# A change to a kernel

A Trainium2 kernel in raw Bass. Each change is traced through the code before it is run; then its result is given, and at the end why.

## The inputs

From the reference program:

~~~python
kernel_name = 'mk_gnn_preln_d2_gnn_r16_192b42'
~~~

The reference program's inputs, by name, type and shape:

~~~text
x: float32 [3125, 256]
src: int32 [100000]
dst: int32 [100000]
edge_attr_64: float32 [100000, 64]
edge_type_16: int32 [100000]
L0_gnn_W1: float32 [320, 256]
L0_gnn_b1: float32 [256]
L0_gnn_W2: float32 [256, 256]
L0_gnn_b2: float32 [256]
L0_gnn_Wg: float32 [320, 256]
L0_gnn_bg: float32 [256]
L0_gnn_gamma: float32 [256]
L0_gnn_beta: float32 [256]
L1_gnn_Wf: float32 [16, 256, 256]
L1_gnn_Wb: float32 [16, 256, 256]
L1_gnn_loop_weight: float32 [256, 256]
L1_gnn_forward_bias: float32 [256]
L1_gnn_backward_bias: float32 [256]
L1_gnn_self_bias: float32 [256]
~~~

## The kernel

This version passes the check below. Parts that the changes do not touch are left out, as marked.

~~~python
import concourse.bass as bass
from concourse import mybir
from contextlib import ExitStack
F32 = mybir.dt.float32
F32R = mybir.dt.float32r
I32 = mybir.dt.int32
ALU = mybir.AluOpType
ACT = mybir.ActivationFunctionType
AX = mybir.AxisListType
RMAX = bass.bass_isa.ReduceOp.max
P = 128
NODES, H, DE, RELS = 3125, 256, 64, 16
# ... lines 13 to 16 left out
J = 4
SE = J * P
ST = -(-EDGES // SE)
COLS = ST * J
HK = H // P
AW = H + 2
# ... lines 23 to 26 left out
GB = 5
# ... lines 28 to 36 left out
RR = COLS // RG
RP = ST // RG
GS = 4
# ... lines 40 to 50 stand in the diff
    proj = [nc.dram_tensor(f"proj{d}", (RELS * NPAD, H), F32, kind="Internal").ap() for d in range(2)]
    sorted1 = nc.dram_tensor("sorted1", (P, COLS), F32, kind="Internal").ap()
    sorted2 = nc.dram_tensor("sorted2", (P, COLS), F32, kind="Internal").ap()
    ctx = ExitStack()
    with ctx:
        def sb(name, shape, dt=F32):
            return ctx.enter_context(nc.sbuf_tensor(name, shape, dt))
# ... lines 58 to 61 left out
        res = sb("res", [P, NB, H])
        acc = sb("acc", [P, NB, AW])
        stats = sb("stats", [P, NB, 6])
        mv = sb("mv", [P, NB, 2])
        rstd = sb("rstd", [P, NB])
        nmr = sb("nmr", [P, NB])
        inv = sb("inv", [P, NB])
        eps_t = sb("eps_t", [P, 1])
        ones_c = sb("ones_c", [P, 1])
        ws = sb("ws", [P, 2, 2, 2 * H], F32R)
        w2s = ws[:, 0, :, :].rearrange("p c (k f) -> p c k f", k=HK)
        wbs = ws[:, 1, :, :]
        bias_k = sb("bias_k", [P, 2, H], F32R)
        ones_k = sb("ones_k", [P, P], F32R)
# ... lines 76 to 83 stand in the diff
        dst_f = sb("dst_f", [P, COLS])
        src_f = sb("src_f", [P, COLS])
        row_src = sb("row_src", [P, COLS], I32)
        src_t = sb("src_t", [P, COLS], I32)
        key = sb("key", [P, COLS])
        srt = sb("srt", [P, COLS])
        row_dst = sb("row_dst", [P, COLS], I32)
        tops = sb("tops", [P, 8 * S2])
        win = [sb(f"win{k}", [1, ST], I32) for k in range(2)]
        slot = sb("slot", [P, GS, J], I32)
        gslot = sb("gslot", [P, 2 * RF, J], I32)
        gslot2 = sb("gslot2", [P, RS, J], I32)
        onehot = sb("onehot", [P, 3, J, P])
        fa = sb("fa", [P, 10240])
        pbuf = fa[:, 0:4096].rearrange("p (a j f) -> p a j f", a=2, j=J)
        gate = fa[:, 4096:6144].rearrange("p (a j f) -> p a j f", a=2, j=J)
        ea = fa[:, 8192:8192 + SE].rearrange("p (a e) -> p a e", a=2)
# ... lines 101 to 104 left out
        w2raw = fa[:, 7232:7744]
        wtop = fa[:, 9216:10240].rearrange("p (k f) -> p k f", k=HK)
        bias_raw = fa[0:2, 6144:6144 + 2 * H].rearrange("p (d f) -> p d f", d=2)
# ... lines 108 to 115 stand in the diff
        wraw = fa[:, 8192:10240].rearrange("p (a k r f) -> p a k r f", a=2, k=HK, r=2)
        wred = fa[:, 6800:6800 + 2 * ST].rearrange("p (a s) -> p a s", a=2)
        ohf = onehot[:, :, :, :].rearrange("p a j n -> p a (j n)")
        wex = [t.rearrange("p (a s) -> p a s", a=2) for t in (ohf[0:1, 1, 0:2 * ST], fa[0:1, 7624:7624 + 2 * ST])]
        wall = [t.rearrange("p (a s) -> p a s", a=2) for t in (ohf[:, 2, 0:2 * ST], fa[:, 7232:7232 + 2 * ST])]
        hr = sb("hr", [P, 16896], F32R)
# ... lines 122 to 124 left out
        msg_all = hr[:, 5120:5120 + 4 * J * AW].rearrange("p (a c j f) -> p a c j f", a=2, c=2, j=J)
        msg_counts = hr[:, 5120:5120 + 4 * J * AW].bitcast(F32).rearrange("p (a c j f) -> p a c j f", a=2, c=2, j=J)[:, :, 0, :, H:AW]
        msg = msg_all[:, :, :, :, 0:H]
        onehot0 = hr[:, 9248:9248 + 3 * SE].rearrange("p (a j n) -> p a j n", a=3, j=J)
        hT = hr[:, 0:12800].rearrange("p (c k n) -> p c k n", c=2, k=HK)
        wsp = hr[:, 12800:16896].rearrange("p (a c k f) -> p a c k f", a=2, c=2, k=HK)
# ... lines 131 to 133 left out
        raw2 = hr[:, 0:RS * J * AW].bitcast(F32).rearrange("p (a j f) -> p a j f", a=RS, j=J)
        onehot2 = [fa[:, c:c + 2 * SE].rearrange("p (j n) -> p j n", j=J) for c in (8192, 9216, 4224, 5248, 2064, 3096)]
        further_onehot = fa[:, 6272:6272 + SE].rearrange("p (j n) -> p j n", j=J)
        PARTS = ((1, 0), (0, 1), (0, 0))
        pu = pb("pu", [P, HK, SE])
# ... lines 139 to 146 stand in the diff
        s_memset = sem("s_memset")
        s_x = [sem(f"s_xin{k}") for k in range(2)]
        s_wt = sem("s_wt")
# ... lines 150 to 188 left out
        s_gath = [[sem(f"s_gath{k}_{h}") for h in range((2, RF, RS)[k])] for k in range(3)]
# ... lines 190 to 199 left out
        s_mlo = sem("s_mlo")
        s_oh = [sem(f"s_oh{k}") for k in range(3)]
        s_agg = [sem(f"s_agg{k}") for k in range(3)]
        s_add = [sem(f"s_add{k}") for k in range(3)]
        s_xoh = [sem(f"s_xoh{k}") for k in range(3)]
        s_xadd = [sem(f"s_xadd{k}") for k in range(3)]
        s_ones = sem("s_ones")
        s_rows2 = sem("s_rows2")
        s_xagg = [sem(f"s_xagg{k}") for k in range(3)]
        s_self = sem("s_self")
        s_sb = sem("s_sb")
# ... lines 211 to 214 left out
        s_pev = [sem(f"s_pev{k}") for k in range(5)]
# ... lines 216 to 221 left out
        def past(s, n):
            return not isinstance(s, int) or s >= n
        def group(g):
            return range(GB * g, GB * (g + 1))
        def turned(k, b):
            bank = (pa[:, 0, 0:H], pa[:, 1, 0:H], pc[:, 2, :])[b % (3 if k else 2)]
            return bank.rearrange("p (k n) -> p k n", k=HK)
        def evacuate(eng, copy, q, b):
            n = b % 5
            eng.wait_ge(s_proj, NB * q + b + 1)
            if b >= 5:
# ... lines 233 to 239 stand in the diff
            with eng.Fori(0, ST // 2 - 1) as i:
                yield 2 * i + 2, 0, i + 1
                yield 2 * i + 3, 1, i + 1
        def windows_of(eng, k, s, n):
            _, words = nc.values_load_multi_w_load_instructions(
                win[k][0:1, bass.ds(s, n)], engines=(eng.engine,), min_val=0, max_val=(1 << 24) - 1,
                skip_runtime_bounds_check_because="the program packs them")
            return [(bounded(eng, w & 31), bounded(eng, (w >> 5) & 31), (w >> 10) & 0x3FFF) for w in words]
        def bounded(eng, v):
            return eng.snap(nc.s_assert_within(v, 0, NB - 1, skip_runtime_bounds_check_because="they are blocks' numbers"))
        def quads(eng):
            for n in range(GS):
                yield n, n, 0
            with eng.Fori(1, ST // GS) as i:
                for n in range(GS):
                    yield GS * i + n, n, i
        def sixteens(eng):
            def sixteen(i):
                for m in range(2 * RF):
                    yield 2 * RF * i + GS + m, (GS + m) % RF, 2 * i + (GS + m) // RF, (GS + m) % (2 * RF)
# ... lines 260 to 262 left out
            with eng.Fori(1, (ST - GS) // (2 * RF) - 1) as i:
                yield from sixteen(i)
            yield from sixteen((ST - GS) // (2 * RF) - 1)
        def twelves(eng):
            def twelve(i):
                for m in range(RS):
                    yield RS * i + GS + m, (GS + m) % RS, i + (GS + m) // RS
# ... lines 270 to 272 left out
            with eng.Fori(1, (ST - GS) // RS - 1) as i:
# ... lines 274 to 276 left out
        def _(sp):
# ... lines 278 to 288 left out
            for s, par, pair in supertiles(sp):
                if past(s, 2):
                    sp.wait_ge(s_eal, s - 1)
                sp.dma_start(ea[:, par, :], ea_t[bass.ds(s, 1), :, :].rearrange("o d e -> (o d) e")).then_inc(s_ea[par], 16)
            wv = Wrel.rearrange("(q r) (k p) f -> q p k r f", r=2, p=P)
            pv = [proj[d].rearrange("(q r b p) f -> q p b r f", r=2, b=NB, p=P) for d in range(2)]
            def load_weights(q, par):
                for kk in range(HK):
                    sp.dma_start(wraw[:, par, kk, :, :],
                                 wv[bass.ds(q, 1), :, kk, :, :].rearrange("q p r f -> (q p) r f")).then_inc(s_wrel[par], 16)
            def store_projections(q, d):
                for b in range(NB):
                    n = b % 5
                    sp.wait_ge(s_pev[n], 5 * q + b // 5 + 1)
                    sp.dma_start(pv[d][bass.ds(q - d * (NQ // 2), 1), :, b, :, :].rearrange("q p r f -> (q p) r f"),
                                 pstage[n]).then_inc(s_pst[n], 16)
# ... lines 305 to 314 left out
            sp.wait_ge(s_add[0], ST)
# ... lines 316 to 324 left out
            with sp.Fori(NQ // 4, NQ // 4 + 2) as i:
# ... lines 326 to 333 left out
            with sp.Fori(NQ // 4 + 2, NQ // 2 - 1) as i:
# ... lines 335 to 345 left out
        def _(pool):
            nc.gpsimd.iota(slot_iota, pattern=[[1, P]], base=0, channel_multiplier=0)
            nc.gpsimd.iota(slot_base, pattern=[[P, NB]], base=0, channel_multiplier=0)
            nc.gpsimd.memset(ident[:, :], 0.0).then_inc(s_pool, 1)
            pool.wait_ge(s_pool, 1)
            nc.gpsimd.affine_select(out=ident[:, :], in_=ident[:, :], compare_op=ALU.not_equal, fill=1.0,
                                    base=0, pattern=[[-1, P]], channel_multiplier=1).then_inc(s_memset, 1)
            def reduce_windows(k):
# ... lines 354 to 359 stand in the diff
            reduce_windows(0)
            for k in range(TS):
                pool.wait_ge(s_tabst[k], 16 * -(-(NB - k) // TS))
            pool.wait_ge(s_idx, 48)
            nc.gpsimd.tensor_copy(slot[:, 0:2, :].rearrange("p a j -> p (a j)"), src_t[:, 0:2 * J]).then_inc(s_plan, 1)
            pool.wait_ge(s_ready, 1)
            def gather_nodes(s, n):
                if past(s, 2):
                    pool.wait_ge(s_u, s - 1)
                    pool.wait_ge(s_gsum, s - 1)
                pool.wait_ge(s_plan, s if past(s, 2) else 1)
                pool.sem_inc(s_go, 1)
                for j in range(J):
                    if j == J // 2 and past(s, 3):
                        pool.wait_ge(s_msg, s - 2)
                        pool.sem_inc(s_go, 1)
                    pool.indirect_dma_start(pbuf[:, n % 2, j, :], None, ptab[:, :],
                                            bass.IndirectOffsetOnAxis(ap=slot[:, n, j:j + 1], axis=0)
                                            ).then_inc(s_gath[0][n % 2], 16)
                    if not isinstance(s, int) or s + 2 < ST:
                        of = s + 2 if isinstance(s, int) else pool.snap(nc.s_assert_within(s + 2, 0, ST - 1, skip_runtime_bounds_check_because="the last are left out"))
                        last = nc.gpsimd.tensor_copy(slot[:, (n + 2) % GS, j:j + 1], src_t[:, bass.ds(J * of + j, 1)])
# ... lines 382 to 385 left out
            with pool.Fori(1, ST // GS - 1) as i:
# ... lines 387 to 391 left out
            def copy_index(slots, at, j, rows, s, done):
                s = s if isinstance(s, int) else pool.snap(nc.s_assert_within(s, 0, ST - 1, skip_runtime_bounds_check_because="the last are left out"))
                last = nc.gpsimd.tensor_copy(slots[:, at, j:j + 1], rows[:, bass.ds(J * s + j, 1)])
                if j == J - 1:
                    last.then_inc(done, 1)
            def ends(s, ahead):
                return isinstance(s, int) and s + ahead >= ST
# ... lines 399 to 408 stand in the diff
                    if s == RF - 1:
                        pool.wait_ge(s_self, NB)
                pool.sem_inc(s_go, 1)
                for j in range(J):
                    pool.indirect_dma_start(gbuf[n][:, j, :], None, proj[0][:, :],
                                            bass.IndirectOffsetOnAxis(ap=gslot[:, at, j:j + 1], axis=0)
                                            ).then_inc(s_gath[1][n], 16)
                    if not ends(s, RF):
                        copy_index(gslot, (at + RF) % (2 * RF), j, row_src, s + RF, s_rows)
            reduce_windows(1)
            nc.gpsimd.tensor_copy(gslot2[:, 0:RS - GS, :].rearrange("p a j -> p (a j)"), row_dst[:, 0:(RS - GS) * J]).then_inc(s_rows2, 1)
            for n in range(5):
                pool.wait_ge(s_pst[n], 16 * 5 * NQ)
            for s, n, rnd in twelves(pool):
                if past(s, RS):
                    pool.wait_ge(s_agg[2], s - RS + 2)
                pool.wait_ge(s_rows2, s - RS + GS + 2 if past(s, RS - GS) else 1)
                pool.sem_inc(s_go, 1)
                for j in range(J):
                    pool.indirect_dma_start(raw2[:, n, j, 0:H], None, proj[1][:, :],
                                            bass.IndirectOffsetOnAxis(ap=gslot2[:, n, j:j + 1], axis=0)
                                            ).then_inc(s_gath[2][n], 16)
                    if not ends(s, RS - GS):
                        if j == 0 and past(s, GS):
                            pool.wait_ge(s_gath[2][(n - GS) % RS], 16 * J * (rnd + 1 if n >= GS else rnd))
                        copy_index(gslot2, (n - GS) % RS, j, row_dst, s + RS - GS, s_rows2)
        @block.scalar
        def _(act):
# ... lines 437 to 439 left out
            def normalise(k, b, src, func):
                if k == 0 and b in (0, XA):
                    act.wait_ge(s_norm[k], 1 + b // XA)
                elif k == 2 and b % GB == 0:
                    act.wait_ge(s_norm[k], b // GB + 1)
# ... lines 445 to 459 left out
            def table_high(b):
# ... lines 461 to 463 left out
                nc.scalar.copy(hTt[:, b % 2, 0, :, :], pa[:, b % 2, 0:H].rearrange("p (k n) -> p k n", k=HK)).then_inc(s_thi, 1)
            act.wait_ge(s_wt, 64)
            nc.scalar.copy(wtops[:, 0, :, :], wtop).then_inc(s_wthi, 1)
# ... lines 467 to 475 left out
            def features_high(s, par, pair):
# ... lines 477 to 480 left out
                nc.scalar.copy(eas[:, par, 0, :], ea[:, par, :]).then_inc(s_eah, 1)
# ... lines 482 to 491 left out
            def messages_high(s, par):
                act.wait_ge(s_msg, s + 1)
                if past(s, 2):
                    act.wait_ge(s_add[0], s - 1)
                nc.scalar.copy(msg[:, par, 0, :, :], gate[:, par, :, :]).then_inc(s_mhi, 1)
# ... lines 497 to 507 left out
            with act.Fori(1, ST // GS - 1) as r:
# ... lines 509 to 511 left out
            def transposed_high(b):
                act.wait_ge(s_tr[1], b + 1)
                nc.scalar.copy(hT[:, 0, :, b * P:(b + 1) * P], turned(1, b)).then_inc(s_hhi, 1)
            def relations(i, next_i):
                for u in range(2):
                    if next_i is True or u == 0:
                        weights_high(2 * i + u + 1, 1 - u, i + u)
                    for b in range(NB):
                        evacuate(act, nc.scalar.copy, 2 * i + u, b)
            def weights_high(q, par, half):
                act.wait_ge(s_wrel[par], 16 * HK * (half + 1))
                if past(q, 2):
                    act.wait_ge(s_proj, NB * (q - 1))
                nc.scalar.copy(wsp[:, par, 0, :, :].rearrange("p k f -> p (k f)"),
                               wraw[:, par, :, :, :].rearrange("p k r f -> p (k r f)")).then_inc(s_whi, 1)
            def node_group(g):
                if g < NB // GB:
                    sqrt_var(1, g, GB * g, GB * (g + 1))
                if g == 0:
                    weights_high(0, 0, 0)
# ... lines 532 to 539 stand in the diff
                    sqrt_var(2, g, GB * g, GB * (g + 1))
                elif g == NB // GB:
                    weights_high(1, 1, 0)
            for g in range(NB // GB + 2):
                node_group(g)
            weights_high(2, 0, 1)
            for b in range(NB):
                evacuate(act, nc.scalar.copy, 1, b)
            with act.Fori(1, NQ // 4) as i:
                relations(i, True)
            with act.Fori(NQ // 4, NQ // 2 - 1) as i:
                relations(i, True)
            relations(NQ // 2 - 1, False)
            for b in range(NB):
                act.wait_ge(s_mean, b + 1)
                nc.scalar.copy(acc[:, b, :], iota[:, 0:1].to_broadcast([P, AW])).then_inc(s_zero[1], 1)
        @block.tensor
        def _(pe):
            def transposes(k, b):
# ... lines 559 to 562 left out
                for kk in range(HK):
                    last = nc.tensor.transpose(turned(k, b)[:, kk, :], acc[:, b, kk * P:(kk + 1) * P], ident[:, :])
                last.then_inc(s_tr[k], 1)
            def table(b):
# ... lines 567 to 569 left out
                for n, (a, c) in enumerate(PARTS):
                    for kk in range(HK):
                        last = nc.tensor.matmul(pu[:, b % 2, :], hTt[:, b % 2, a, kk, :], wtops[:, c, kk, :],
                                                start=(n == kk == 0), stop=(n == 2 and kk == HK - 1))
# ... lines 574 to 597 left out
            def edge_products(s, par, pair):
                pe.wait_ge(s_eal, s + 1)
                if past(s, 1):
                    pe.wait_ge(s_gsum, s)
                for jj in range(2):
                    for n, (a, c) in enumerate(PARTS):
                        for h, half in enumerate(HALVES):
                            last = nc.tensor.matmul(pg[:, 2 * h + jj, :], eas[half, par, a, jj * P:(jj + 1) * P],
                                                    wbs[half, c, H:2 * H], start=(jj == n == 0), stop=(jj == 1 and n == 2))
                last.then_inc(s_g, 1)
                if past(s, 1):
                    pe.wait_ge(s_ulo, s)
                for kk in range(HK):
                    for n, (a, c) in enumerate(PARTS):
                        for h, half in enumerate(HALVES):
                            nc.tensor.matmul(pu[:, h, kk * SE // 2:(kk + 1) * SE // 2], wbs[half, c, kk * P:(kk + 1) * P],
                                             eas[half, par, a, :], start=(kk == n == 0), stop=False)
                if past(s, 2):
                    core_bias(s - 1)
                pe.wait_ge(s_gath[0][par], 16 * J * (pair + 1))
                for kk in range(HK):
                    for j in range(J):
                        at = kk * SE // 2 + j % 2 * P
                        last = nc.tensor.matmul(pu[:, j // 2, at:at + P], pbuf[:, par, j, kk * P:(kk + 1) * P],
                                                ident[:, :], is_transpose=True, start=False, stop=(kk == 1 and j % 2 == 1))
                last.then_inc(s_u, 1)
            def core(s, par):
                pe.wait_ge(s_ulo, s + 1)
                for jj in range(0, J, 2):
                    for j in (jj, jj + 1):
                        for n, (a, c) in enumerate(PARTS):
                            for kk in range(HK):
# ... lines 630 to 667 stand in the diff
                    for j in range(J):
                        last = nc.tensor.matmul(out[:, 0:AW], keys[:, j, :], raw2[:, n, j, :], start=(j == 0), stop=(j == J - 1))
                    return last
                pe.wait_ge(s_oh[2], s + 1)
                pe.wait_ge(s_gath[2][n], 16 * J * (rnd + 1))
                if past(s, 3):
                    pe.wait_ge(s_add[2], s - 2)
                for c in range(2):
                    last = products2(pair_sums[n % 3][:, c, :], onehot2[n % HS][:, :, c * P:(c + 1) * P])
                last.then_inc(s_agg[2], 1)
                with pe.If(hi > lo + 1):
                    with pe.Fori(lo + 2, hi + 1) as b:
                        pe.wait_ge(s_xadd[2], wx + b)
                        pe.wait_ge(s_xoh[2], wx + b)
                        products2(further_sums, further_onehot).then_inc(s_xagg[2], 1)
# ... lines 683 to 688 left out
            def l0_pair(i, first=False):
                w = ([None] if first else []) + windows_of(pe, 0, 2 * i - 3 + first, 3 - first)
                for u in range(2):
                    edge_products(2 * i + u, u, i)
                    if w[u] is not None:
                        sum_messages_further(1 - u, w[u])
                    core(2 * i - 1 + u, 1 - u)
                    sum_messages(2 * i - 2 + u, u, w[u + 1])
            l0_pair(1, first=True)
            with pe.Fori(2, ST // 2) as i:
                l0_pair(i)
            w = windows_of(pe, 0, ST - 3, 3)
            sum_messages_further(1, w[0])
            core_bias(ST - 1)
            core(ST - 1, 1)
            for u in range(2):
# ... lines 705 to 719 stand in the diff
                for u in range(2):
                    pe.wait_ge(s_wlo, 2 * i + u + 1)
                    for b in range(NB):
                        project(2 * i + u, u, b, 0)
            for g in range(NB // GB):
                for b in group(g):
# ... lines 726 to 728 left out
                for b in group(g):
# ... lines 730 to 734 left out
            with pe.Fori(1, NQ // 4) as i:
                forward_relations(i)
            pe.wait_ge(s_split, 2)
            for b in range(NB):
# ... lines 739 to 745 stand in the diff
                    pe.wait_ge(s_wlo, q + 1)
                    project(q, u, 0, 1)
                    for m in range(QS):
                        project(q, u, m + 1, 1)
# ... lines 750 to 756 stand in the diff
            for n, w in enumerate(w4):
                sum_backward(n, n, 0, w)
            with pe.Fori(0, (ST - GS) // RS) as i:
                for m, w in enumerate(windows_of(pe, 1, RS * i + GS, RS)):
                    sum_backward(RS * i + GS + m, (GS + m) % RS, i + (GS + m) // RS, w)
        @block.vector
        def _(dve):
# ... lines 764 to 780 left out
            def evacuate_hT(k, b):
# ... lines 782 to 786 left out
                else:
                    cols = slice(b * P, (b + 1) * P)
                    dve.wait_ge(s_hhi, b + 1)
                    nc.vector.tensor_tensor(hT[:, 1, :, cols], pt, hT[:, 0, :, cols], ALU.subtract).then_inc(s_hT[k], 1)
# ... lines 791 to 828 left out
            def store_table(b):
# ... lines 830 to 832 left out
                nc.vector.tensor_tensor(tstage[:, b % TS, :], pu[:, b % 2, :], brow[:, :], ALU.add).then_inc(s_tabc, 1)
# ... lines 834 to 859 left out
            for b in range(NB):
# ... lines 861 to 865 left out
                elif b == 2:
                    window_extremes(0, scr[0])
                elif b == 4:
# ... lines 869 to 871 left out
                elif b == 6:
                    ln_scales(0, 1, XA, NB)
                elif b == 8:
                    edge_tables()
                elif b == 11:
                    edge_rows()
                elif b == 14:
# ... lines 879 to 883 left out
            def add_gathered(s, par, pair):
                dve.wait_ge(s_g, s + 1)
                dve.wait_ge(s_gath[0][par], 16 * J * (pair + 1))
                if past(s, 2):
                    dve.wait_ge(s_mlo, s - 1)
                nc.vector.tensor_tensor(gate[:, par, :, :], pg[:, :, :], pbuf[:, par, :, H:2 * H], ALU.add).then_inc(s_gsum, 1)
# ... lines 890 to 892 left out
            def relu_low(s, par):
                dve.wait_ge(s_relu, s + 1)
# ... lines 895 to 907 stand in the diff
                                                      in1=keys[:, bass.ds(J * s, J)].unsqueeze(2).to_broadcast([P, J, width]),
                                                      op0=ALU.add, op1=ALU.is_equal)
            def messages(s, par):
                dve.wait_ge(s_core, s + 1)
                dve.wait_ge(s_gate, s + 1)
                nc.vector.tensor_tensor(gate[:, par, :, :], gate[:, par, :, :], pc[:, :, :], ALU.mult).then_inc(s_msg, 1)
            def messages_low(s, par):
                dve.wait_ge(s_mhi, s + 1)
                if past(s, 2):
# ... lines 917 to 943 stand in the diff
                if past(s, HS):
                    dve.wait_ge(s_agg[2], s - HS + 1)
                match_nodes(onehot2[n], iota_p, lo, s, src_f).then_inc(s_oh[2], 1)
            def add2(s, n, w):
                lo, hi, wx = w
                first = dve.snap(nc.s_assert_within(lo, 0, NB - 2, skip_runtime_bounds_check_because="the windows are kept two blocks wide"))
                dve.wait_ge(s_xadd[2], wx + lo + 2)
                if past(s, 1):
                    dve.wait_ge(s_add[2], s)
                dve.wait_ge(s_agg[2], s + 1)
                t = acc[:, bass.ds(first, 2), :]
                nc.vector.tensor_tensor(t, t, pair_sums[n % 3][:, :, 0:AW], ALU.add).then_inc(s_add[2], 1)
                with dve.If(hi > lo + 1):
                    with dve.Fori(lo + 2, hi + 1) as b:
                        dve.wait_ge(s_xadd[2], wx + b)
                        match_nodes(further_onehot, iota_p[:, 0:P], b, s, src_f).then_inc(s_xoh[2], 1)
                        dve.wait_ge(s_add[2], s + 1)
                        dve.wait_ge(s_xagg[2], wx + b)
                        t = acc[:, bass.ds(b, 1), :].rearrange("p o f -> p (o f)")
                        nc.vector.tensor_tensor(t, t, further_sums[:, 0:AW], ALU.add).then_inc(s_xadd[2], 1)
            def add_first(s, par, w):
                lo, hi, wx = w
                dve.wait_ge(s_xadd[0], wx + lo + 1)
                if past(s, 1):
                    dve.wait_ge(s_add[0], s)
                dve.wait_ge(s_agg[0], s + 1)
# ... lines 970 to 976 stand in the diff
                    dve.wait_ge(s_add[0], s + 1)
                    dve.wait_ge(s_xadd[0], wx + b)
                    dve.wait_ge(s_xagg[0], wx + b)
                    t = acc[:, bass.ds(b, 1), 0:AW].rearrange("p o f -> p (o f)")
                    nc.vector.tensor_tensor(t, t, pa[:, 1 - par, 0:AW], ALU.add).then_inc(s_xadd[0], 1)
                with dve.If(hi > lo):
# ... lines 983 to 989 stand in the diff
                link(nc.vector.tensor_tensor(part, part, beta_b[:, :].unsqueeze(1).to_broadcast([P, b1_ - b0, H]), ALU.add))
            add_beta(0, NB // 2 + 1)
# ... lines 992 to 1001 left out
            relu_low(0, 0)
            features_low(2, 0)
# ... lines 1004 to 1010 stand in the diff
                for u in range(2):
                    if not (last and u):
                        features_low(2 * i + u + 1, 1 - u)
                    add_gathered(2 * i + u, u, i)
                    relu_low(2 * i + u, u)
# ... lines 1016 to 1022 stand in the diff
            with dve.Fori(2, ST // 2 - 1) as i:
                l0_pair(i)
            l0_pair(ST // 2 - 1, last=True)
            w = windows_of(dve, 0, ST - 3, 3)
# ... lines 1027 to 1033 stand in the diff
            add_first(ST - 1, 1, w[2])
            add_further(ST - 1, 1, w[2])
            dve.wait_ge(s_xadd[0], w[2][2] + w[2][1] + 1)
            dve.wait_ge(s_add[0], ST)
            def inverse_degrees():
                link(nc.vector.tensor_scalar(inv[:, :], acc[:, :, H], 1.0, None, ALU.max))
                link(nc.vector.reciprocal(inv[:, :], inv[:, :]))
            def weights_low(q, par):
                dve.wait_ge(s_whi, q + 1)
                nc.vector.tensor_tensor(wsp[:, par, 1, :, :].rearrange("p k f -> p (k f)"),
                                        wraw[:, par, :, :, :].rearrange("p k r f -> p (k r f)"),
                                        wsp[:, par, 0, :, :].rearrange("p k f -> p (k f)"), ALU.subtract).then_inc(s_wlo, 1)
            def centre(g):
                dve.wait_ge(s_var[1], g + 1)
                for b in group(g):
                    last = nc.vector.scalar_tensor_tensor(out=acc[:, b, 0:H], in0=acc[:, b, 0:H], scalar=mv[:, b, 0:1],
                                                          in1=gamma_b[:, :], op0=ALU.subtract, op1=ALU.mult)
                link(last)
            def residual(g):
                dve.wait_ge(s_std[1], g + 1)
                link(nc.vector.reciprocal(rstd[:, GB * g:GB * (g + 1)], rstd[:, GB * g:GB * (g + 1)]))
                for b in group(g):
                    last = nc.vector.scalar_tensor_tensor(out=res[:, b, :], in0=acc[:, b, 0:H], scalar=rstd[:, b:b + 1],
                                                          in1=res[:, b, :], op0=ALU.mult, op1=ALU.add)
                last.then_inc(s_x1, 1)
            for g in range(NB // GB + 1):
                if g < NB // GB:
                    ln_statistics(1, acc, GB * g, GB * (g + 1))
                if g == 1:
                    weights_low(0, 0)
                if g >= 1:
                    ln_scales(2, g - 1, GB * (g - 1), GB * g)
                if g < NB // GB:
# ... lines 1067 to 1085 left out
            nc.vector.memset(acc[:, :, :], 0.0).then_inc(s_zero[0], 1)
            nc.vector.tensor_tensor(res[:, :, :], res[:, :, :], sbias_b[:, :].unsqueeze(1).to_broadcast([P, NB, H]),
                                    ALU.add).then_inc(s_sb, 1)
            dve.wait_ge(s_zero[0], 1)
            dve.wait_ge(s_sb, 1)
            def sort_step(before, c):
                if not isinstance(before, int) or before > 0:
                    dve.wait_ge(s_sort, before)
                    dve.sem_inc(s_step, 1)
# ... lines 1095 to 1097 left out
                dve.sem_inc(s_step, 1)
                nc.vector.match_replace(out=key[:, :], in_to_replace=top, in_values=key[:, :], imm_value=0.0).then_inc(s_sort, 1)
            def keep_sorted(before, it, n):
# ... lines 1101 to 1103 left out
                nc.vector.tensor_copy(srt[:, bass.ds(8 * it, 8 * n)], tops[:, 0:8 * n]).then_inc(s_sort, 1)
# ... lines 1105 to 1119 left out
            def sort_region(i, u, half):
# ... lines 1121 to 1124 left out
                for c in range(2 * half, steps if half == QS // 2 - 1 else 2 * half + 2):
                    sort_step(before + 2 * c, c)
                if half == QS // 2 - 1:
# ... lines 1128 to 1131 left out
            with dve.Fori(1, NQ // 4) as i:
# ... lines 1133 to 1143 left out
            def block_of(t, b):
                return t[:, bass.ds(b, 1), 0:H].rearrange("p o f -> p (o f)")
            def mean(b, done):
                nc.vector.scalar_tensor_tensor(out=res[:, b, :], in0=acc[:, b, 0:H], scalar=inv[:, b:b + 1],
                                               in1=res[:, b, :], op0=ALU.mult, op1=ALU.add).then_inc(done, 1)
            def forward_bias(b):
                return nc.vector.scalar_tensor_tensor(out=res[:, b, :], in0=fbias_p, scalar=some[:, b:b + 1],
                                                      in1=res[:, b, :], op0=ALU.mult, op1=ALU.add)
            def backward_mean():
                inverse_degrees()
                for b in range(NB):
                    mean(b, s_final)
# ... lines 1156 to 1166 stand in the diff
                for u in range(2):
                    q = 2 * i + NQ // 2 + u
# ... lines 1169 to 1195 stand in the diff
            for b in range(NB):
                last = forward_bias(b)
            link(last)
# ... lines 1199 to 1206 left out
            for n, w2 in enumerate(windows_of(dve, 1, 2, 2)):
                compare2(n + 2, n + 2, w2)
            backward(0, 0, windows_of(dve, 1, 0, 2 * GS), GS)
            with dve.Fori(0, (ST - GS) // HS - 1) as i:
                backward(HS * i + GS, GS, windows_of(dve, 1, HS * i + GS, HS + GS), GS)
            w = windows_of(dve, 1, ST - HS, HS)
            backward(ST - HS, GS, w, 0)
            w = w[-1]
            dve.wait_ge(s_xadd[2], w[2] + w[1] + 1)
            dve.wait_ge(s_add[2], ST)
# ... lines 1217 to 1219 left out
def kernel(**inputs):
# ... lines 1221 to 1223 left out
    def order(a, fill):
        a = np.asarray(a)
        full = np.full((ST * SE,) + a.shape[1:], fill, a.dtype)
# ... lines 1227 to 1251 left out
~~~

## The check

Each version is built for the chip and then run in the instruction-level simulator with its race detector on. The run must end, and the outputs must be finite and agree with the reference within bounds. A version can fail by a data race, a semaphore race, a deadlock, NaN or inf, wrong values, a read of memory that it has not written, or a refusal by the build. The simulator fills memory that was never written with NaN and refuses most reads of bytes that still belong to an earlier tile.

## Change 1, to the kernel above

~~~diff
--- before.py
+++ after.py
@@ -40,11 +40,12 @@
 QS = 24
 RS = 12
 HS = 6
-RF = 8
+RF = 6
+FB = 3
 assert ST == GS + QS * NQ // 2 and QS % GS == 0 and QS == NB - 1
 assert ST % 2 == 0 and NQ % 2 == 0 and NB % 5 == 0 and (NB - 1) % OB == 0
 assert ST % GS == 0 and COLS % RG == 0 and ST % RG == 0 and SI == S1 * (NQ // 2) + 2 == 2 * (S2 + QS)
-assert (ST - GS) % RS == 0 and (ST - GS) % (2 * RF) == 0 and 2 * QS % RF == 0
+assert (ST - GS) % RS == 0 and (ST - GS) % (2 * RF) == 0 and 2 * QS % RF == 0 and 2 * QS % FB == 0
 def gnn_program(nc, x, dst_l, src_l, typ_l, ea_t, W1, b1, W2, b2, Wg, bg, gamma, beta,
                 Wrel, Wl, fbias, bbias, sbias, out):
     ptab = nc.dram_tensor("ptab", (NPAD, 2 * H), F32, kind="Internal").ap()
@@ -76,8 +77,9 @@
         some = sb("some", [P, NB])
         rows_a = sb("rows_a", [P, 4 * H])
         brow, gamma_b, beta_b = rows_a[:, 0:2 * H], rows_a[:, 2 * H:3 * H], rows_a[:, 3 * H:4 * H]
-        rows_b = sb("rows_b", [P, 4 * H])
-        fbias_b, sbias_b = rows_b[:, 0:H], rows_b[:, H:2 * H]
+        fbias_b = sb("fbias_b", [P, H])
+        sbias_b = sb("sbias_b", [P, H])
+        onehot_f = sb("onehot_f", [P, J, P])
         ident = sb("ident", [P, P])
         iota = sb("iota", [P, P])
         base = sb("base", [P, NB])
@@ -108,8 +110,10 @@
         bias_raw2 = fa[DE:DE + 2, 6144:6144 + H].rearrange("p (d f) -> p d f", d=1)
         gbuf = [t.rearrange("p (j f) -> p j f", j=J) for t in
                 [fa[:, n * J * H:(n + 1) * J * H] for n in range(GS)]
-                + [rows_a[:, :], ws[:, 1, :, :].bitcast(F32).rearrange("p c f -> p (c f)"), rows_b[:, :],
-                   ws[:, 0, :, :].bitcast(F32).rearrange("p c f -> p (c f)")]]
+                + [ws[:, n, :, :].bitcast(F32).rearrange("p c f -> p (c f)") for n in (1, 0)]]
+        onehot1 = [onehot[:, n, :, :] for n in range(3)] + [onehot_f[:, :, :]] + [
+            rows_a[:, n * SE:(n + 1) * SE].rearrange("p (j n) -> p j n", j=J) for n in range(2)]
+        further_onehot1 = src_t[:, 0:SE].bitcast(F32).rearrange("p (j n) -> p j n", j=J)
         pstage = [fa[:, 4224 + n * 512:4736 + n * 512].rearrange("p (r f) -> p r f", r=2) for n in range(5)]
         wlraw = fa[:, 7232:7744]
         src_blk = fa[:, 7232:7232 + COLS]
@@ -139,8 +143,8 @@
         pg = pb("pg", [P, J, H])
         pc = pb("pc", [P, J, H])
         pa = pb("pa", [P, 2, SE])
-        pslots = [pu[:, 0, :], pu[:, 1, :], pg[:, 0:2, :].rearrange("p j f -> p (j f)"),
-                  pg[:, 2:4, :].rearrange("p j f -> p (j f)"), pc[:, 0:2, :].rearrange("p j f -> p (j f)")]
+        pslots = [pu[:, 0, :], pu[:, 1, :], pg[:, 0:2, :].rearrange("p j f -> p (j f)")]
+        sums1 = [pa[:, 0, 0:H], pa[:, 1, 0:H], pg[:, 2, :]]
         pair_sums = [pu[:, :, :], pg[:, :, :].rearrange("p (a j) f -> p a (j f)", a=2), pa[:, :, :]]
         further_sums = pc[:, 0:2, :].rearrange("p j f -> p (j f)")
         iota_p, fbias_p = pc[:, 2, :], pc[:, 3, :]
@@ -233,7 +237,7 @@
                 eng.wait_ge(s_pst[n], 16 * (5 * q + b // 5))
             elif past(q, 1):
                 eng.wait_ge(s_pst[n], 16 * 5 * q)
-            copy(pstage[n].rearrange("p r f -> p (r f)"), pslots[n]).then_inc(s_pev[n], 1)
+            copy(pstage[n].rearrange("p r f -> p (r f)"), pslots[b % 3]).then_inc(s_pev[n], 1)
         def supertiles(eng):
             yield 0, 0, 0
             yield 1, 1, 0
@@ -354,6 +358,8 @@
                 pool.wait_ge(s_wmm[k], 1)
                 nc.gpsimd.partition_all_reduce(wall[k].rearrange("p a s -> p (a s)"),
                                                wred.rearrange("p a s -> p (a s)"), P, RMAX).then_inc(s_wall[k], 1)
+            pool.sem_inc(s_add[1], 1)
+            pool.sem_inc(s_agg[1], 2)
             for k in range(3):
                 for c, more in ((s_xoh[k], 0), (s_xagg[k], 0), (s_xadd[k], 1)):
                     pool.sem_inc(c, NB + more)
@@ -399,10 +405,9 @@
             nc.gpsimd.tensor_copy(gslot[:, 0:RF, :].rearrange("p a j -> p (a j)"), row_src[:, 0:RF * J]).then_inc(s_rows, 1)
             for n in range(5):
                 pool.wait_ge(s_pst[n], 16 * 5 * (NQ // 2))
-            pool.wait_ge(s_sb, 1)
             for s, n, rnd, at in sixteens(pool):
                 if past(s, RF):
-                    pool.wait_ge(s_agg[1], s - RF + 2)
+                    pool.wait_ge(s_agg[1], s - RF + 4)
                     pool.wait_ge(s_rows, s - RF + 2)
                 else:
                     pool.wait_ge(s_rows, 1)
@@ -532,8 +537,8 @@
                 for n in range(GB + 1):
                     if 1 <= g <= NB // GB and n < GB:
                         normalise(2, group(g - 1)[n], res, ACT.Relu)
-                    if g >= 2 and n >= 1:
-                        evacuate(act, nc.scalar.copy, 0, group(g - 2)[n - 1])
+                    if g >= 2 and n < GB:
+                        evacuate(act, nc.scalar.copy, 0, group(g - 2)[n])
                     if 1 <= g <= NB // GB and n >= 1:
                         transposed_high(group(g - 1)[n - 1])
                 if g < NB // GB:
@@ -630,38 +635,42 @@
                                 last = nc.tensor.matmul(pc[:, j, :], uT[:, par, a, j // 2, kk, j % 2 * P:(j % 2 + 1) * P], w2s[:, c, kk, :],
                                                         start=False, stop=(j == jj + 1 and n == 2 and kk == HK - 1))
                 last.then_inc(s_core, 1)
-            def products(k, bank, at, parts):
-                keys = onehot if k else onehot0
+            def products(out, keys, parts):
                 todo = [(j, rows) for rows in parts for j in range(J)]
                 for n, (j, rows) in enumerate(todo):
                     _, _, width = rows.shape
-                    last = nc.tensor.matmul(pa[:, bank, 0:width], keys[:, at, j, :], rows[:, j, :],
+                    last = nc.tensor.matmul(out[:, 0:width], keys[:, j, :], rows[:, j, :],
                                             start=(n == 0), stop=(n == len(todo) - 1))
                 return last
-            def sum_edges(k, s, par, rows, arrived, w):
+            def counted(par):
+                return [msg_all[:, par, 0, :, :], msg[:, par, 1, :, :]]
+            def sum_messages(s, par, w):
                 lo, hi, wx = w
-                pe.wait_ge(s_oh[k], s + 1)
-                pe.wait_ge(*arrived)
+                pe.wait_ge(s_oh[0], s + 1)
+                pe.wait_ge(s_mlo, s + 1)
                 if past(s, 2):
-                    pe.wait_ge(s_add[k], s - 1)
-                pe.wait_ge(s_xadd[k], wx + lo + 1)
-                products(k, par, par, rows).then_inc(s_agg[k], 1)
-            def sum_further(k, par, rows, w):
+                    pe.wait_ge(s_add[0], s - 1)
+                pe.wait_ge(s_xadd[0], wx + lo + 1)
+                products(pa[:, par, :], onehot0[:, par, :, :], counted(par)).then_inc(s_agg[0], 1)
+            def sum_messages_further(par, w):
                 lo, hi, wx = w
                 with pe.If(hi > lo):
                     with pe.Fori(lo + 1, hi + 1) as b:
-                        pe.wait_ge(s_xadd[k], wx + b)
-                        pe.wait_ge(s_xoh[k], wx + b)
-                        products(k, 1 - par, 2, rows).then_inc(s_xagg[k], 1)
-            def counted(par):
-                return [msg_all[:, par, 0, :, :], msg[:, par, 1, :, :]]
-            def sum_messages(s, par, w):
-                sum_edges(0, s, par, counted(par), (s_mlo, s + 1), w)
-            def sum_messages_further(par, w):
-                sum_further(0, par, counted(par), w)
-            def sum_projections(k, s, n, rnd, w):
-                sum_edges(k, s, n % 2, [gbuf[n]], (s_gath[k][n], 16 * J * (rnd + 1)), w)
-                sum_further(k, n % 2, [gbuf[n]], w)
+                        pe.wait_ge(s_xadd[0], wx + b)
+                        pe.wait_ge(s_xoh[0], wx + b)
+                        products(pa[:, 1 - par, :], onehot0[:, 2, :, :], counted(par)).then_inc(s_xagg[0], 1)
+            def sum_projections(s, n, rnd, w):
+                lo, hi, wx = w
+                pe.wait_ge(s_oh[1], s + 1)
+                pe.wait_ge(s_gath[1][n], 16 * J * (rnd + 1))
+                if past(s, FB):
+                    pe.wait_ge(s_add[1], s - FB + 2)
+                products(sums1[n % FB], onehot1[n], [gbuf[n]]).then_inc(s_agg[1], 1)
+                with pe.If(hi > lo):
+                    with pe.Fori(lo + 1, hi + 1) as b:
+                        pe.wait_ge(s_xadd[1], wx + b)
+                        pe.wait_ge(s_xoh[1], wx + b)
+                        products(further_sums, further_onehot1, [gbuf[n]]).then_inc(s_xagg[1], 1)
             def sum_backward(s, n, rnd, w):
                 lo, hi, wx = w
                 def products2(out, keys):
@@ -705,15 +714,16 @@
                 sum_messages(ST - 2 + u, u, w[u + 1])
                 sum_messages_further(u, w[u + 1])
             def project(q, u, b, d):
-                n = b % 5
-                if b >= 5 or past(q, 1):
-                    pe.wait_ge(s_pev[n], 5 * q + b // 5)
+                if b >= 3:
+                    pe.wait_ge(s_pev[(b - 3) % 5], 5 * q + (b - 3) // 5 + 1)
+                elif past(q, 1):
+                    pe.wait_ge(s_pev[(4, 2, 3)[b]], 5 * q)
                 if d:
-                    nc.tensor.matmul(pslots[n].rearrange("p (r f) -> p r f", r=2), ones_k[:, :],
+                    nc.tensor.matmul(pslots[b % 3].rearrange("p (r f) -> p r f", r=2), ones_k[:, :],
                                      bias_k[:, 1:2, :].to_broadcast([P, 2, H]), start=True, stop=False)
                 for m, (a, c) in enumerate(PARTS):
                     for kk in range(HK):
-                        last = nc.tensor.matmul(pslots[n], hT[:, a, kk, b * P:(b + 1) * P], wsp[:, u, c, kk, :],
+                        last = nc.tensor.matmul(pslots[b % 3], hT[:, a, kk, b * P:(b + 1) * P], wsp[:, u, c, kk, :],
                                                 start=(not d and m == 0 and kk == 0), stop=(m == 2 and kk == HK - 1))
                 last.then_inc(s_proj, 1)
             def forward_relations(i):
@@ -739,7 +749,7 @@
                 own(b)
             pe.wait_ge(s_selfadd, NB)
             for n, w in enumerate(windows_of(pe, 0, 0, GS)):
-                sum_projections(1, n, n, 0, w)
+                sum_projections(n, n, 0, w)
             with pe.Fori(0, NQ // 4) as i:
                 for u in range(2):
                     q = 2 * i + NQ // 2 + u
@@ -750,7 +760,7 @@
                         t = QS * u + m
                         if m % GS == 0:
                             w = windows_of(pe, 0, 2 * QS * i + GS + t, GS)
-                        sum_projections(1, 2 * QS * i + GS + t, (GS + t) % RF, 2 * QS // RF * i + (GS + t) // RF, w[m % GS])
+                        sum_projections(2 * QS * i + GS + t, (GS + t) % RF, 2 * QS // RF * i + (GS + t) // RF, w[m % GS])
             pe.wait_ge(s_win[1], 1)
             w4 = windows_of(pe, 1, 0, GS)
             pe.wait_ge(s_ones, 1)
@@ -895,13 +905,20 @@
                 nc.vector.scalar_tensor_tensor(out=uT[:, par, 1, :, :, :].rearrange("p h k e -> p h (k e)"), in0=pu[:, :, :], scalar=0.0,
                                                in1=uT[:, par, 0, :, :, :].rearrange("p h k e -> p h (k e)"),
                                                op0=ALU.max, op1=ALU.subtract).then_inc(s_ulo, 1)
-            def one_hot(k, s, par, keys, w):
+            def one_hot(s, par, w):
                 lo, hi, wx = w
                 if past(s, 2):
-                    dve.wait_ge(s_agg[k], s - 1)
-                compare(k, par, lo, s, keys).then_inc(s_oh[k], 1)
-            def compare(k, at, b, s, keys):
-                return match_nodes((onehot0, onehot)[k][:, at, :, :], iota_p[:, 0:P] if k else iota[:, :], b, s, keys)
+                    dve.wait_ge(s_agg[0], s - 1)
+                compare(par, lo, s).then_inc(s_oh[0], 1)
+            def compare(at, b, s):
+                return match_nodes(onehot0[:, at, :, :], iota[:, :], b, s, dst_f)
+            def compare1(s, n, w):
+                lo, hi, wx = w
+                if past(s, GS):
+                    dve.wait_ge(s_agg[1], s - RF + 3)
+                match_nodes(onehot1[n], iota_p[:, 0:P], lo, s, dst_f).then_inc(s_oh[1], 1)
+            def further1(b, s):
+                match_nodes(further_onehot1, iota_p[:, 0:P], b, s, dst_f).then_inc(s_xoh[1], 1)
             def match_nodes(out, numbers, b, s, keys):
                 _, _, width = out.shape
                 return nc.vector.scalar_tensor_tensor(out=out, in0=numbers.unsqueeze(1).to_broadcast([P, J, width]), scalar=base[:, bass.ds(b, 1)],
@@ -917,27 +934,26 @@
                     dve.wait_ge(s_add[0], s - 1)
                 nc.vector.tensor_tensor(msg[:, par, 1, :, :], gate[:, par, :, :], msg[:, par, 0, :, :],
                                         ALU.subtract).then_inc(s_mlo, 1)
-            def add_sums(k, s, par, keys, width, w):
+            def add1(s, n, w):
                 lo, hi, wx = w
                 def add_block(b):
-                    dve.wait_ge(s_add[k], s + 1)
-                    dve.wait_ge(s_xadd[k], wx + b)
-                    dve.wait_ge(s_xagg[k], wx + b)
-                    t = acc[:, bass.ds(b, 1), 0:width].rearrange("p o f -> p (o f)")
-                    nc.vector.tensor_tensor(t, t, pa[:, 1 - par, 0:width], ALU.add).then_inc(s_xadd[k], 1)
+                    dve.wait_ge(s_add[1], s + 2)
+                    dve.wait_ge(s_xadd[1], wx + b)
+                    dve.wait_ge(s_xagg[1], wx + b)
+                    t = acc[:, bass.ds(b, 1), 0:H].rearrange("p o f -> p (o f)")
+                    nc.vector.tensor_tensor(t, t, further_sums[:, 0:H], ALU.add).then_inc(s_xadd[1], 1)
                 with dve.If(hi > lo):
-                    compare(k, 2, bounded(dve, lo + 1), s, keys).then_inc(s_xoh[k], 1)
-                dve.wait_ge(s_xadd[k], wx + lo + 1)
-                if past(s, 1):
-                    dve.wait_ge(s_add[k], s)
-                dve.wait_ge(s_agg[k], s + 1)
-                t = acc[:, bass.ds(lo, 1), 0:width].rearrange("p o f -> p (o f)")
-                nc.vector.tensor_tensor(t, t, pa[:, par, 0:width], ALU.add).then_inc(s_add[k], 1)
+                    further1(bounded(dve, lo + 1), s)
+                dve.wait_ge(s_xadd[1], wx + lo + 1)
+                dve.wait_ge(s_add[1], s + 1)
+                dve.wait_ge(s_agg[1], s + 3)
+                t = acc[:, bass.ds(lo, 1), 0:H].rearrange("p o f -> p (o f)")
+                nc.vector.tensor_tensor(t, t, sums1[n % FB], ALU.add).then_inc(s_add[1], 1)
                 with dve.If(hi > lo):
                     with dve.If(hi > lo + 1):
                         with dve.Fori(lo + 2, hi + 1) as b:
                             add_block(b - 1)
-                            compare(k, 2, b, s, keys).then_inc(s_xoh[k], 1)
+                            further1(b, s)
                     add_block(hi)
             def compare2(s, n, w):
                 lo, hi, wx = w
@@ -970,7 +986,7 @@
                 t = acc[:, bass.ds(lo, 1), 0:AW].rearrange("p o f -> p (o f)")
                 nc.vector.tensor_tensor(t, t, pa[:, par, 0:AW], ALU.add).then_inc(s_add[0], 1)
                 with dve.If(hi > lo):
-                    compare(0, 2, bounded(dve, lo + 1), s, dst_f).then_inc(s_xoh[0], 1)
+                    compare(2, bounded(dve, lo + 1), s).then_inc(s_xoh[0], 1)
             def add_further(s, par, w):
                 lo, hi, wx = w
                 def add_block(b):
@@ -983,7 +999,7 @@
                     with dve.If(hi > lo + 1):
                         with dve.Fori(lo + 2, hi + 1) as b:
                             add_block(b - 1)
-                            compare(0, 2, b, s, dst_f).then_inc(s_xoh[0], 1)
+                            compare(2, b, s).then_inc(s_xoh[0], 1)
                     add_block(hi)
             def add_beta(b0, b1_):
                 part = res[:, b0:b1_, :]
@@ -1004,7 +1020,7 @@
             add_gathered(1, 1, 0)
             relu_low(1, 1)
             messages(0, 0)
-            one_hot(0, 0, 0, dst_f, windows_of(dve, 0, 0, 1)[0])
+            one_hot(0, 0, windows_of(dve, 0, 0, 1)[0])
             messages_low(0, 0)
             def l0_pair(i, first=False, last=False):
                 w = ([None] if first else []) + windows_of(dve, 0, 2 * i - 3 + first, 4 - first)
@@ -1016,7 +1032,7 @@
                     if w[u] is not None:
                         add_further(2 * i + u - 3, 1 - u, w[u])
                     messages(2 * i - 1 + u, 1 - u)
-                    one_hot(0, 2 * i - 1 + u, 1 - u, dst_f, w[u + 2])
+                    one_hot(2 * i - 1 + u, 1 - u, w[u + 2])
                     add_first(2 * i - 2 + u, u, w[u + 1])
                     messages_low(2 * i - 1 + u, 1 - u)
             l0_pair(1, first=True)
@@ -1027,7 +1043,7 @@
             add_further(ST - 3, 1, w[0])
             add_beta(NB // 2 + 1, NB)
             messages(ST - 1, 1)
-            one_hot(0, ST - 1, 1, dst_f, w[2])
+            one_hot(ST - 1, 1, w[2])
             add_first(ST - 2, 0, w[1])
             messages_low(ST - 1, 1)
             add_further(ST - 2, 0, w[1])
@@ -1156,11 +1172,8 @@
             for b in range(NB):
                 add_own(b)
             dve.wait_ge(s_selfadd, NB)
-            w = windows_of(dve, 0, 0, GS)
-            one_hot(1, 0, 0, dst_f, w[0])
-            for n in range(1, GS):
-                one_hot(1, n, n % 2, dst_f, w[n])
-                add_sums(1, n - 1, 1 - n % 2, dst_f, H, w[n - 1])
+            for n, w in enumerate(windows_of(dve, 0, 0, GS)):
+                compare1(n, n, w)
             with dve.Fori(0, NQ // 4) as i:
                 with dve.If(i > NQ // 4 - 2):
                     order_by_source()
@@ -1169,27 +1182,30 @@
                     for m in range(QS):
                         s = 2 * QS * i + GS + QS * u + m
                         if m % GS == 0:
-                            w = windows_of(dve, 0, s - 1, GS + 1)
+                            w = windows_of(dve, 0, 2 * QS * i + QS * u + m, 2 * GS)
                         if m % 2 == 1:
                             with dve.If(i < 2):
                                 sort_region(i, u, m // 2)
-                        one_hot(1, s, m % 2, dst_f, w[m % GS + 1])
-                        add_sums(1, s - 1, 1 - m % 2, dst_f, H, w[m % GS])
+                        compare1(s, (GS + QS * u + m) % RF, w[m % GS + GS])
+                        add1(2 * QS * i + QS * u + m, (QS * u + m) % RF, w[m % GS])
                         if m == 1 and u == 0:
                             weights_low(q + 1, 1)
                         elif m == 1:
                             with dve.If(i < NQ // 4 - 1):
                                 weights_low(q + 1, 0)
-            w = windows_of(dve, 0, ST - 1, 1)[0]
+            w = windows_of(dve, 0, ST - GS, GS)
+            for n in range(GS - 1):
+                add1(ST - GS + n, (ST - GS + n) % RF, w[n])
+            w = w[-1]
             windows(1)
             dve.wait_ge(s_win[1], 1)
             for n in range(5):
                 dve.wait_ge(s_pst[n], 16 * 5 * NQ)
             for n, w2 in enumerate(windows_of(dve, 1, 0, 2)):
                 compare2(n, n, w2)
-            add_sums(1, ST - 1, 1, dst_f, H, w)
+            add1(ST - 1, (ST - 1) % RF, w)
             dve.wait_ge(s_xadd[1], w[2] + w[1] + 1)
-            dve.wait_ge(s_add[1], ST)
+            dve.wait_ge(s_add[1], ST + 1)
             for b in range(NB):
                 mean(b, s_mean)
             dve.wait_ge(s_mean, NB)
~~~

### Trace

1. The hunks, in order.
   - RF goes from 8 to 6, and FB=3 is new.
   - `rows_b` is replaced by `fbias_b`, `sbias_b` and `onehot_f`.
   - `gbuf` has six slots; 4 and 5 are `ws[:,1]` and `ws[:,0]`. `onehot1` has six slots, two of them in `rows_a`. `further_onehot1` lies in `src_t`.
   - `pslots` has three banks. `sums1` is pa0, pa1 and `pg[:,2,:]`.
   - `evacuate` reads `pslots[b % 3]`.
   - Pool adds 1 to `s_add[1]` and 2 to `s_agg[1]`.
   - The pool gather drops its `s_sb` wait and uses `s - RF + 4`.
   - ACT evacuates one n earlier.
   - PE sums are split into layer-0 and layer-1 forms, and `project` has new waits.
   - DVE gets `compare1` and `add1`, with adds lagging compares by four, and a new tail.

2. Sizes. `rows_b` held 4096 B per partition. The new tensors take 1024 + 1024 + 2048 = 4096 B, so growth is zero. `src_t` has COLS columns. With NB=25 and NQ=16, ST = 4+24*8 = 196 and COLS=784, so 0:512 fits. The asserts hold: 192%12=0, 48%6=0, 48%3=0.

3. PSUM banks. The Trainium skill's PSUM page says a bank is 2 KiB and that two engines on one bank and quadrant collide. pg and pc have two banks each. pslots[2] is pg's first bank and sums1[2] is pg's second. `further_sums` is pc's first bank, while iota_p and fbias_p are in pc's second. sums1[0] and sums1[1] are the two pa banks. Nothing concurrent shares a bank, and no two accumulation groups are open in one.

4. Projection slots. Slot b%3 was last filled by b-3, and `s_pev[(b - 3) % 5]` must reach 5q+(b-3)//5+1. b=3, q=0: s_pev[0]>=1, evacuation of block 0. b=24: s_pev[1]>=5q+5, block 21. At a new q, slots 0, 1 and 2 were last used by 24, 22 and 23, residues 4, 2 and 3, each with 5 per q. `(4, 2, 3)[b]` with 5q matches.

5. Could three slots deadlock the node groups? If PE projects group 0 before it transposes group 1, project(3) and project(4) need evacuations 0 and 1. ACT at g=2 evacuates 0 at n=0 and 1 at n=1, both before `transposed_high` of block 5. Then PE goes on to transpose 5. project(6) and project(7) need evacuations 3 and 4, at n=3 and n=4. project(8) needs 5, in g=3, after group 1's transposes. The moved evacuation closes this for the order assumed; PE's lines 726 to 734 are left out.

6. Semaphore offsets. The pool increments stand outside `reduce_windows`, so they run once, long before any gather and thus before PE's first s_agg[1] increment.
   - `compare1(s)`: the onehot slot was used by sum s-6, which gives count s-5, plus 2 = s-3. The code has s-RF+3 = s-3. s=4 waits for 1 and s=5 for 2, met by pool alone; s=6 waits for 3, which is sum 0.
   - `sum_projections(s)`: the bank was used by s-3, so adds must be s-2, plus 1 = s-1, as coded. s=3 waits for 2, which is add 0.
   - `add1(s)`: s_agg >= s+3 is sum s, and s_add >= s+1 is all earlier adds. The further add uses s+2.
   - Gather s: s_agg >= s-2 means sum s-5 is done, which on PE follows all of s-6's further products. The final wait is ST+1 = 197.

7. Slot numbers. `sixteens` gives 16 dozens, with n=(4+m)%6 and rnd=2i+(4+m)//6. PE's round is 8i+(4+t)//6 and agrees. `gslot` has 12 places, and `ends(s, 6)` holds only in the last unrolled dozen. In the DVE tail 192+n gives slots 0..3. Window indices w[m%4] and w[m%4+4] cover s-4 and s.

8. Startup. PE's sum(3) waits for add1(0). DVE does compares 0..3, then compare1(4) with a wait of 1, then add1(0), needing sum 0. No cycle.

9. New buffers. gbuf[5]=ws[:,0] is guarded by `if s == RF - 1: pool.wait_ge(s_self, NB)`, now s=5, the right slot. gbuf[4]=ws[:,1] was last read by layer-0 PE work, and the s_pst waits follow it. The removed s_sb wait protected sbias_b when it lay in a gather slot; it no longer does. rows_a is overwritten at s=4 and 5 by DVE, which read gamma_b in `centre` earlier; brow's reader `store_table` is older. src_t's pool copies feed s_plan and the gathers that DVE awaited. Any later reader in the left-out sort lines is unseen.

10. Does the further matmul have its matching waits? DVE writes `further_onehot1` once add_block has awaited s_xagg of the former block. PE awaits s_xadd wx+b and s_xoh wx+b, so both `further_sums` and the one-hot are free. The removed s_xadd wait before the primary products guarded the shared pa bank, which is no longer shared.

11. Can the lag of four close a cycle through the weights? At m=1 of q, DVE's `weights_low(q+1)` waits for ACT's `weights_high(q+1)`, which waits for s_proj >= NB*q. PE's last project of q-1 follows sum(S-2), S being q's first supertile. If S-2 has hi>lo, its further product needs `further1` from add1(S-2), which DVE reaches at m=2. DVE has then done only add1(S-3). That is a cycle, conditional on the data.

12. Which supertiles? For q=9..15 they are 26, 50, ..., 170, all congruent to 2 modulo 8. q=8 needs only the forward projects and is free. If destinations are sorted and near uniform, a block of 128 nodes holds about 4096 edges = 8 supertiles. Boundaries then fall near multiples of 8, within about 0.3 supertile, so 24(q-8)+2 lies inside one block. `pe.If(hi > lo)` is skipped there and the cycle stays open. Skewed degrees could close it. The drawing of the inputs and `order_by_source` are left out.

13. Handover to layer 2. pair_sums[1]=pg is written after s_oh[2]>=2, behind add1(194), the last reader of pg[:,2]. pa is written after compare2(2), behind add1(195). pu was evacuated, since the gathers follow all s_pst waits. These are ordered.

14. Weighing. Counts, slots and banks agree throughout. The riskiest new access is `compare1` overwriting a six-deep one-hot slot, closed by `dve.wait_ge(s_agg[1], s - RF + 3)`. The remaining danger is the data-dependent hang of step 11, which even degrees avoid. The forecast is a pass, with deadlock as the main alternative.

Verdict before the run: it passes the check (chance of passing: 71 in 100).

### Result

The version passed the check. It also gave the right result on a Trainium2 chip.

## Why change 1 passed

A near version deadlocked:

~~~text
DeadlockException: Deadlock detected!
simulate(): machine quiescent with 30 timeline(s) still parked — deadlock:
  core 0 I-12265: parked on SemWait { wait: SyncWait { sync_type: semaphore, id: 136, ant_name: Some("s_tr1"), wait_mode: sem_ge_imm, wait_value: Some(6), wait_reg: None }, receive_overhead_ns: 11 }
  core 0 I-1524: parked on SemWait { wait: SyncWait { sync_type: semaphore, id: 214, ant_name: Some("s_zero0"), wait_mode: sem_ge_imm, wait_value: Some(1), wait_reg: None }, receive_overhead_ns: 35 }
[cut]
~~~

From that version to this one:

~~~diff
--- before.py
+++ after.py
@@ -538,6 +538,6 @@
                     if 1 <= g <= NB // GB and n < GB:
                         normalise(2, group(g - 1)[n], res, ACT.Relu)
-                    if g >= 2 and n >= 1:
-                        evacuate(act, nc.scalar.copy, 0, group(g - 2)[n - 1])
+                    if g >= 2 and n < GB:
+                        evacuate(act, nc.scalar.copy, 0, group(g - 2)[n])
                     if 1 <= g <= NB // GB and n >= 1:
                         transposed_high(group(g - 1)[n - 1])
~~~

Three projection slots replace five, so `project` at b=3 and b=4 now waits for evacuations 0 and 1: `pe.wait_ge(s_pev[(b - 3) % 5], 5 * q + (b - 3) // 5 + 1)`. The easiest break is the handshake in `node_group`. Its ACT queue also waits in `transposed_high` for PE's transposes, and ACT executes its queue in order, as the skill's strict FIFO states.

The near version issued `evacuate` for `group(g - 2)[n - 1]`. At g=2 ACT does evacuation 0, then `transposed_high(5)`, whose wait is `s_tr[1]` >= 6. The printed `s_tr1` wait has this semaphore and this value, 6. PE, likely in `project(4)`, wants evacuation 1, which ACT reaches only at n=2. The `s_zero0` waiter is likely downstream, since the memset that raises it comes after the node groups. The message does not name the PE wait, and PE's group lines are partly left out.

With `if g >= 2 and n < GB` and `group(g - 2)[n]`, evacuations 0 and 1 both precede `transposed_high(5)`. At g=3, evacuations 5 and 6 precede `transposed_high(10)`, which is what `project(8)` and `project(9)` need. The rule comes from the code's waits and the in-order queue; the message shows a wait with the semaphore and value of its ACT side, and the pass after moving only the evacuation agrees with it.

The offset counts also agree: 1 on `s_add[1]`, 2 on `s_agg[1]`.

The trace in hindsight. Step 5 decided it: it found the slot handshake and the moved evacuation that keeps it open, resting on PE lines left out. The near run supports that assumed order.

Step 12 is false in "For q=9..15 they are 26, 50, ..., 170". `weights_low(q + 1, 0)` is under `dve.If(i < NQ // 4 - 1)`, so it is skipped at q=15; the list is q=9..14, supertiles 26 to 146.

Step 11's cycle stands in the passing code by its waits. The pass suggests that these six supertiles do not cross a block with these inputs; other inputs are not run. Step 12's even degrees were a guess, as the input drawing is left out. Step 9's `src_t` readers rested on unseen lines; the pass reports no race there.

To carry over. When a change cuts the number of PSUM slots between two engines, list each slot wait against the in-order queue of the engine that frees it, and check that the freeing copy precedes any wait there on the first engine's later work.
